# A change to a kernel

A Trainium2 kernel in Tile. Each change is traced through the code before it is run; then its result is given, and at the end why.

## The inputs

From the reference program:

~~~python
kernel_name = 'mk_flamingo_gated_d2_seqx_r8_d89b05'
~~~

The reference program's inputs, by name, type and shape:

~~~text
x: float32 [16, 64, 256]
ctx_2048: float32 [16, 64, 256]
mask_BxS2_ik0: int32 [16, 64]
g_xattn: float32 [2]
g_ffn: float32 [2]
L0_xattn_Wq: float32 [256, 256]
L0_xattn_bq: float32 [256]
L0_xattn_Wk: float32 [256, 256]
L0_xattn_bk: float32 [256]
L0_xattn_Wv: float32 [256, 256]
L0_xattn_bv: float32 [256]
L0_xattn_Wo: float32 [256, 256]
L0_xattn_bo: float32 [256]
L0_xattn_ln_gamma: float32 [256]
L0_xattn_ln_beta: float32 [256]
L0_xattn_residual_scale: float32 []
L0_ffn_rw1: float32 [256, 128]
L0_ffn_rw2: float32 [128, 8]
L0_ffn_w1: float32 [8, 256, 1024]
L0_ffn_b1: float32 [8, 1024]
L0_ffn_w2: float32 [8, 1024, 256]
L0_ffn_b2: float32 [8, 256]
L1_ffn_gate_weight: float32 [64, 256]
L1_ffn_inv_mapping: int32 [8, 8]
L1_ffn_mask_up_W: float32 [8, 256, 8]
L1_ffn_gate_W: float32 [8, 176, 256]
L1_ffn_gate_qa: float32 [8, 8, 8, 256]
L1_ffn_gate_qb: float32 [8, 8, 176, 8]
L1_ffn_gate_scale: float32 [8, 176]
L1_ffn_up_W: float32 [8, 176, 256]
L1_ffn_up_qa: float32 [8, 8, 8, 256]
L1_ffn_up_qb: float32 [8, 8, 176, 8]
L1_ffn_up_scale: float32 [8, 176]
L1_ffn_down_W: float32 [8, 256, 176]
L1_ffn_down_qa: float32 [8, 8, 8, 176]
L1_ffn_down_qb: float32 [8, 8, 256, 8]
L1_ffn_down_scale: float32 [8, 256]
L1_ffn_sh_gate_W: float32 [352, 256]
L1_ffn_sh_up_W: float32 [352, 256]
L1_ffn_sh_down_W: float32 [256, 352]
~~~

## The kernel

This version passes the check below. Parts that the changes do not touch are left out, as marked.

~~~python
from contextlib import ExitStack
import numpy as np
import concourse.bass as bass
import concourse.tile as tile
from concourse import mybir
from concourse.bass import ts
from concourse.masks import make_identity
from concourse._compat import with_exitstack
F32 = mybir.dt.float32
I32 = mybir.dt.int32
AF = mybir.ActivationFunctionType
ALU = mybir.AluOpType
AX = mybir.AxisListType
PSUM = bass.MemoryType.PSUM
DRAM = bass.MemoryType.DRAM
P = 128
B, S, H = 16, 64, 256
NT = B * S
NJ = NT // P
NB = NT // 512
NH, HD = 16, 16
HP = NH // 2
E0, I0 = 8, 1024
NM = I0 // P
E1, F1, K1, R1, I1 = 64, 8, 8, 8, 176
IC = I1 // 2
KR = K1 * R1
ISH = 352
SH = [(0, 128), (128, 128), (256, 96)]
LIM = 1.0e4
EPS = 1e-5
BIG = 3.0e38
WA_G, WA_U, WA_A, WA_QG, WA_QU, WA_N = 0, 352, 704, 960, 1136, 1312
WD_D, WD_A, WD_N = 0, 512, 640
WS_N = 2 * I1 + H
I2 = I1 - P
IB = 64 + I2
X_G, X_U, X_B, X_A, X_H = 0, 128, 256, 368, 496
X_Q, X_QB, X_N = 992, 1120, 1232
D_1, D_A1, D_2, D_A2, D_N = 0, 256, 320, 576, 640
CAP = NT + P
FW = 4
XG = 10
HX = H + 1
class Plan:
    def __init__(self, short):
        self.short = short
        self.ntl = 20 if short else E0 + 2 * NT // P
        self.nfirst = 14 if short else E0 + NT // P
        self.more = self.ntl - E0
        self.groups = [(0, 2), (2, 4), (4, 6), (6, 8)] if short else [(0, 4), (4, 8)]
        self.tag = "s" if short else "g"
@with_exitstack
def flamingo(ctx: ExitStack, tc: tile.TileContext, a, out):
    nc = tc.nc
    flag = ctx.enter_context(tc.tile_pool(name="flag", bufs=1))
    wrong = flag.tile([P, 1], I32, tag="wrong", name="wrong")
    network(tc, a, out, Plan(True), wrong)
    again = nc.values_load(wrong[0:1, 0:1], min_val=0, max_val=1)
    with tc.If(again != 0):
        network(tc, a, out, Plan(False), None)
@with_exitstack
def network(ctx: ExitStack, tc: tile.TileContext, a, out, plan, wrong):
    nc = tc.nc
    v, g, s, pe = nc.vector, nc.gpsimd, nc.scalar, nc.tensor
    const = ctx.enter_context(tc.tile_pool(name="const", bufs=1))
    per = ctx.enter_context(tc.tile_pool(name="per", bufs=1))
    sm = ctx.enter_context(tc.tile_pool(name="sm", bufs=3))
    ps_mm = ctx.enter_context(tc.tile_pool(name="ps_mm", bufs=4, space=PSUM))
    ps_o = ctx.enter_context(tc.tile_pool(name="ps_o", bufs=2, space=PSUM))
    ps_x = ctx.enter_context(tc.tile_pool(name="ps_x", bufs=1, space=PSUM))
    def mm():
        return ps_mm.tile([P, 512], F32, tag="mm", name="mm")
    def po():
        return ps_o.tile([P, 512], F32, tag="po", name="po")
    rt = ctx.enter_context(tc.tile_pool(name="rt", bufs=1))
    dram = ctx.enter_context(tc.tile_pool(name="dram", bufs=1, space=DRAM))
    front = ctx.enter_context(ExitStack())
    x = [per.tile([P, H], F32, tag=f"x{j}", name=f"x{j}") for j in range(NJ)]
    wa = front.enter_context(tc.tile_pool(name="wa", bufs=1))
    ctxT = wa.tile([P, 2, NT], F32, tag="ctxT", name="ctxT")
    wts = {}
    def attention_weights(n, dma):
        wts[n] = t = wa.tile([P, 2, H], F32, tag=n, name=n)
        dma(t, a[n].rearrange("(k p) o -> p k o", p=P))
    def tokens(q, dma):
        for j in range(4 * q, 4 * q + 4):
            dma(x[j], a["x"][ts(j, P), :])
    def context(q):
        for k in range(2):
            nc.sync.dma_start(ctxT[:, k, ts(q, 512)], a["ctxT"][ts(k, P), ts(q, 512)])
    bqk = wa.tile([P, 4], F32, tag="bqk", name="bqk")
    bv = wa.tile([P, P], F32, tag="bv", name="bv")
# ... lines 94 to 104 left out
    ident = const.tile([P, P], F32, tag="ident", name="ident")
    make_identity(nc, ident)
    mhalf = const.tile([P, 1], F32, tag="mhalf", name="mhalf")
    g.memset(mhalf, -0.5)
    neg = const.tile([P, 1], F32, tag="neg", name="neg")
    g.memset(neg, -40000.0)
    ones = const.tile([P, P], F32, tag="ones", name="ones")
    g.memset(ones, 1.0)
    cst = const.tile([P, a["cst"].shape[1]], F32, tag="cst", name="cst")
    nc.sync.dma_start(cst, a["cst"])
    m8, rev8, iota, umask = cst[:, 0:8], cst[:, 8:16], cst[:, 16:17], cst[:, 17:81]
    m8q = const.tile([P, 8], F32, tag="m8q", name="m8q")
    v.tensor_scalar(m8q, m8, 0.25, None, ALU.mult)
    sc = const.tile([P, 5], F32, tag="sc", name="sc")
    nc.sync.dma_start(sc, a["scal"].to_broadcast([P, 5]))
    tg = const.tile([P, 4], F32, tag="tg", name="tg")
    s.activation(tg, sc[:, 1:5], AF.Tanh)
    tgx0, tgx1, tgf0, tgf1 = (tg[:, i : i + 1] for i in range(4))
    rs = const.tile([P, 1], F32, tag="rs", name="rs")
    v.tensor_scalar(rs, sc[:, 0:1], 0.0, 0.3, ALU.max, ALU.min)
    kept = tc.keep_in_program_order
    def layernorm(dsts, srcs, keep=False):
        n = len(srcs)
        mv = sm.tile([P, n, 2], F32, tag=f"mv{n}", name=f"mv{n}")
        rstd = sm.tile([P, n], F32, tag=f"rstd{n}", name=f"rstd{n}")
        for i, src in enumerate(srcs):
            st = sm.tile([P, 6], F32, tag="st", name="st")
# ... lines 132 to 139 left out
    def transposed(dst, tiles, keep=False):
        n = len(tiles)
        for c in range(2):
            p = mm()
            for i, t in enumerate(tiles):
                ins = pe.transpose(p[:, ts(i, P)], t[:, ts(c, P)], ident)
                if keep and c == i == 0:
                    kept(ins)
            s.copy(dst[:, c, :], p[:, : n * P])
    def store(j, src):
        nc.sync.dma_start(out[ts(j, P), :], src)
    xs = dram.tile([E0 * CAP + P, HX], F32, tag="xs", name="xs")
    ys = dram.tile([2 * NT + plan.ntl * P, H], F32, tag="ys", name="ys")
    rw1 = rt.tile([P, 2, P], F32, tag="rw1", name="rw1")
    nc.sync.dma_start(rw1, a["rw1"].rearrange("(k p) o -> p k o", p=P))
    rw2 = rt.tile([P, E0], F32, tag="rw2", name="rw2")
    nc.sync.dma_start(rw2, a["rw2"])
    tri = rt.tile([P, P], F32, tag="tri", name="tri")
    low = rt.tile([P, 2 * E0, 2 * E0], F32, tag="low", name="low")
    thr = rt.tile([P, 8], F32, tag="thr", name="thr")
    eidx = rt.tile([P, 2 * E0], F32, tag="eidx", name="eidx")
    erow = rt.tile([P, E0], F32, tag="erow", name="erow")
    til = rt.tile([P, plan.more], F32, tag="til", name="til")
    spare = rt.tile([P, plan.ntl], F32, tag="spare", name="spare")
    def router_constants():
        def count(t, pattern, base=0, up=0):
            g.iota(t, pattern, base=base, channel_multiplier=up, allow_small_or_imprecise_dtypes=True)
# ... lines 167 to 177 left out
    masks = rt.tile([P, NJ, 2, E0], F32, tag="masks", name="masks")
    lg = rt.tile([P, NJ, E0], F32, tag="lg", name="lg")
    top = rt.tile([P, NJ, 2], F32, tag="top", name="top")
    low1 = rt.tile([P, E0], F32, tag="low1", name="low1")
    upto = rt.tile([P, len(plan.groups), E0], F32, tag="upto", name="upto")
    puts = []
    mk = rt.tile([P, NJ, 2], F32, tag="mk", name="mk")
    own = rt.tile([P, len(plan.groups), 2, E0], F32, tag="own", name="own")
    bad = rt.tile([P, 1], F32, tag="bad", name="bad")
    srow = rt.tile([P, NJ, 2], I32, tag="srow", name="srow")
    fr = front.enter_context(tc.tile_pool(name="fr", bufs=1))
    xna = fr.tile([P, 2, NJ, HX], F32, tag="xna", name="xna")
    xn0 = [[xna[:, k, j] for j in range(NJ)] for k in range(2)]
    def router(q):
        j0, j1 = plan.groups[q]
        js, nj = slice(j0, j1), j1 - j0
        def t4(n, *shape):
            return fr.tile([P, *(shape or (nj, E0))], F32, tag=f"{n}{nj}", name=n)
        def col(t):
            return t.unsqueeze(2).to_broadcast([P, nj, E0])
# ... lines 198 to 210 left out
        px = ps_x.tile([P, 2, 512], F32, tag="px", name="px")
# ... lines 212 to 247 left out
        def send(j, k):
            put = g.indirect_dma_start(
                out=xs,
                out_offset=bass.IndirectOffsetOnAxis(ap=srow[:, j, k : k + 1], axis=0),
                in_=xn0[k][j],
                in_offset=None,
            )
            if plan.short:
                kept(put)
            tc.declare_no_dep(put.ins, group="put" + plan.tag, reason="rows of their own")
            tc.add_to_no_dep_group("put" + plan.tag, put.ins)
# ... lines 259 to 262 left out
    def router_weights():
        d, z = fr.tile([P, NJ, E0], F32, tag="rd", name="rd"), fr.tile([P, NJ, 2], F32, tag="rz", name="rz")
        v.tensor_tensor(d, lg, top[:, :, 0].unsqueeze(2).to_broadcast([P, NJ, E0]), ALU.subtract)
        v.tensor_tensor(z, top, top[:, :, 0].unsqueeze(2).to_broadcast([P, NJ, 2]), ALU.subtract)
        s.activation(d, d, AF.Exp)
        s.activation(z, z, AF.Exp)
        zz = fr.tile([P, NJ], F32, tag="rzz", name="rzz")
        v.tensor_reduce(zz, d, AX.X, ALU.add)
        v.reciprocal(zz, zz)
        v.tensor_tensor(mk, z, zz.unsqueeze(2).to_broadcast([P, NJ, 2]), ALU.mult)
    with ExitStack() as st:
        wk = st.enter_context(tc.tile_pool(name="wk", bufs=2))
        tmp = st.enter_context(tc.tile_pool(name="tmp", bufs=2))
        rows = wa.tile([P, 3, H], F32, tag="rows", name="rows")
        for i in range(3):
            nc.sync.dma_start(rows[:, i, :], a["rows"][i : i + 1, :].to_broadcast([P, H]))
        mi = wa.tile([P, B], I32, tag="mi", name="mi")
        nc.sync.dma_start(mi, a["maskT"])
        mf = wa.tile([P, B], F32, tag="mf", name="mf")
        v.tensor_copy(mf, mi)
        att = wa.tile([P, B], F32, tag="att", name="att")
        v.tensor_scalar(att, mf, 0.5, None, ALU.is_gt)
        nb = wa.tile([P, B], F32, tag="nb", name="nb")
        v.tensor_scalar(nb, att, -1.0, 50.0, ALU.add, ALU.mult)
        zero = wa.tile([P, 4 * HX], F32, tag="zero", name="zero")
# ... lines 288 to 291 left out
        def zeros(n=None):
            for d, w in fills[:n]:
                kept(nc.sync.dma_start(d.rearrange("(p i) d -> p (i d)", p=P), zero[:, :w]))
            del fills[:n]
        def general():
            def clean(dst, src, n):
                fin = tmp.tile([P, 512], F32, tag="fin", name="fin")[:, :n]
                lo = tmp.tile([P, 512], F32, tag="lo", name="lo")[:, :n]
                hi = tmp.tile([P, 512], F32, tag="hi", name="hi")[:, :n]
                v.tensor_scalar(fin, src, 0.0, 0.0, ALU.mult, ALU.is_equal)
                v.tensor_scalar(lo, src, 0.0, -LIM, ALU.min, ALU.max)
                v.tensor_scalar(hi, src, 0.0, LIM, ALU.max, ALU.min)
                v.tensor_tensor(dst, lo, hi, ALU.add)
                v.copy_predicated(dst, fin.bitcast(I32), src)
            zeros()
            router_constants()
            for q in range(NB):
                js = range(4 * q, 4 * q + 4)
                tok = ts(q, 512)
                atT = wk.tile([P, 2, 512], F32, tag="atT", name="atT")
                for c in range(2):
                    clean(atT[:, c, :], ctxT[:, c, tok], 512)
                kT = wk.tile([P, 2, 512], F32, tag="kT", name="kT")
                for i in range(2):
# ... lines 316 to 318 left out
                    raw = tmp.tile([P, 512], F32, tag="raw", name="raw")
                    s.activation(raw, p, AF.Identity, bias=bqk[:, 2 + i : 3 + i])
                    clean(kT[:, i, :], raw, 512)
                V = wk.tile([P, 8, HP, 2, 17], F32, tag="V", name="V")
# ... lines 323 to 325 left out
                for u in range(2):
# ... lines 327 to 338 left out
                    raw = tmp.tile([P, 512], F32, tag="raw", name="raw")
# ... lines 340 to 342 left out
                    vc = tmp.tile([P, 512], F32, tag="vc", name="vc")
# ... lines 344 to 351 left out
                xns = [tmp.tile([P, H], F32, tag="xn", name="xn", bufs=4) for j in js]
                layernorm(xns, [x[j] for j in js])
                for xn in xns:
                    ht = wk.tile([P, H], F32, tag="ht", name="ht", bufs=4)
                    clean(ht, xn, H)
                    hts.append(ht)
                hT = wk.tile([P, 2, 512], F32, tag="hT", name="hT")
                transposed(hT, hts)
                qT = wk.tile([P, 2, 512], F32, tag="qT", name="qT")
                for i in range(2):
# ... lines 362 to 364 left out
                    raw = tmp.tile([P, 512], F32, tag="raw", name="raw")
                    s.activation(raw, p, AF.Identity, bias=bqk[:, i : i + 1])
                    clean(qT[:, i, :], raw, 512)
                def scores(jj):
                    qb = wk.tile([P, 2, HP, P], F32, tag="qb", name="qb")
                    for i, eng in ((0, v), (1, g)):
                        eng.tensor_tensor(
                            qb[:, i],
                            qT[:, i, ts(jj, P)].unsqueeze(1).to_broadcast([P, HP, P]),
                            m8q.unsqueeze(2).to_broadcast([P, HP, P]),
                            ALU.mult,
                        )
                    exs = []
                    for b2 in range(2):
                        bl = 2 * jj + b2
                        b = 8 * q + bl
                        p = mm()
                        for i in range(2):
                            pe.matmul(
                                p[64 * i : 64 * i + 64, :],
                                kT[:, i, ts(bl, S)],
                                qb[:, i, :, ts(b2, S)],
                                start=True,
                                stop=True,
                            )
                        hi = tmp.tile([P, 512], F32, tag="shi", name="shi")
                        lo = tmp.tile([P, 512], F32, tag="slo", name="slo")
                        v.tensor_scalar(hi, p, 0.0, 50.0, ALU.max, ALU.min)
                        v.tensor_scalar(lo, p, 0.0, -50.0, ALU.min, ALU.max)
                        g.tensor_tensor(hi, hi, lo, ALU.add)
                        ex = tmp.tile([P, HP, S], F32, tag="ex", name="ex", bufs=4)
                        s.activation(
                            ex.rearrange("p h q -> p (h q)"), hi, AF.Exp, bias=nb[:, b : b + 1], scale=att[:, b : b + 1]
                        )
                        exs.append(ex)
                    return exs
                def attend(jj, exs):
# ... lines 402 to 414 left out
                    z = sm.tile([P, NH], F32, tag="z", name="z")
                    z2 = sm.tile([P, NH], F32, tag="z2", name="z2")
# ... lines 417 to 421 left out
                    cx = tmp.tile([P, H], F32, tag="cx", name="cx")
# ... lines 423 to 428 left out
                    cxT = tmp.tile([P, 2, P], F32, tag="cxT", name="cxT")
# ... lines 430 to 433 left out
                    d0 = tmp.tile([P, H], F32, tag="d0", name="d0")
                    v.tensor_tensor(d0, pd[:, :H], rows[:, 0, :], ALU.add)
                    d1 = tmp.tile([P, H], F32, tag="d1", name="d1")
                    clean(d1, d0, H)
                    v.tensor_scalar(d1, d1, rs, None, ALU.mult)
                    d2 = tmp.tile([P, H], F32, tag="d2", name="d2")
# ... lines 440 to 448 left out
                for piece in router(q):
                    pass
                for put, *jk in puts:
                    put(*jk)
                puts.clear()
            router_weights()
        def short():
            tgg = wa.tile([P, H], F32, tag="tgg", name="tgg")
            v.tensor_scalar(tgg, rows[:, 1, :], tgx0, rs, ALU.mult, ALU.mult)
            tgb = wa.tile([P, H], F32, tag="tgb", name="tgb")
            v.tensor_scalar(tgb, rows[:, 2, :], tgx0, None, ALU.mult)
            rs2 = wa.tile([P, 1], F32, tag="rs2", name="rs2")
            v.tensor_tensor(rs2, rs, rs, ALU.mult)
            kq = wa.tile([P, 8], F32, tag="kq", name="kq")
            dmv = wa.tile([P, NJ, 2], F32, tag="dmv", name="dmv")
# ... lines 464 to 466 left out
            qp = spreads.enter_context(tc.tile_pool(name="qp", bufs=NB))
            qbs = [qp.tile([P, 2, HP, 512], F32, tag="qb", name="qb") for q in range(NB)]
            def projected(dst, w, src, b, n):
                for i in range(2):
                    p = mm()
                    for k in range(2):
                        pe.matmul(p, wts[w][:, k, ts(i, P)], src(k), start=k == 0, stop=k == 1)
                    s.activation(dst[:, i, :], p, AF.Identity, bias=bqk[:, b + i : b + i + 1])
                    junk = tmp.tile([P, 512], F32, tag="junk", name="junk")
                    s.activation(
                        junk, p, AF.Square, bias=bqk[:, b + i : b + i + 1], accum_out=kq[:, n + i : n + i + 1]
                    )
            def keys_of(q):
                kTs[q] = wk.tile([P, 2, 512], F32, tag="kT", name="kT")
                projected(kTs[q], "WkT", lambda k: ctxT[:, k, ts(q, 512)], 2, 4 * q)
            def values_of(q):
                V = Vs[q]
# ... lines 484 to 503 left out
            def normed_of(q):
                hs[q] = [wk.tile([P, H], F32, tag="h", name="h", bufs=8) for i in range(4)]
                layernorm(hs[q], x[4 * q : 4 * q + 4])
                for j in range(4 * q, 4 * q + 4):
                    g.tensor_tensor(x[j], x[j], tgb, ALU.add)
            def queries_of(q):
                hT = wk.tile([P, 2, 512], F32, tag="hT", name="hT")
                transposed(hT, hs[q])
                qTs[q] = wk.tile([P, 2, 512], F32, tag="qT", name="qT")
                projected(qTs[q], "WqT", lambda k: hT[:, k, :], 0, 4 * q + 2)
            exs, cxs, cts = {}, {}, {}
            att4 = wa.tile([P, B], F32, tag="att4", name="att4")
            v.tensor_scalar(att4, att, 0.25, None, ALU.mult)
            def spread(q):
                for h in range(HP):
                    r = ts(h, HD)
                    kept(nc.sync.dma_start(qbs[q][r, :, h, :], qTs[q][r, :, :]))
            def scores(j):
                exs[j] = ex = tmp.tile([P, 2, 512], F32, tag="ex", name="ex", bufs=3)
                for b2 in range(2):
                    b = 2 * j + b2
                    p = mm()
                    for i in range(2):
                        pe.matmul(
                            p[64 * i : 64 * i + 64, :],
                            kTs[j // 4][:, i, ts(b % 8, S)],
                            qbs[j // 4][:, i, :, ts(b % 8, S)],
                            start=True,
                            stop=True,
                        )
                    s.activation(ex[:, b2, :], p, AF.Exp, bias=nb[:, b : b + 1], scale=att4[:, b : b + 1])
                v.tensor_scalar(ex, ex, 1.0 / e50, e50, ALU.max, ALU.min)
            def attend(j):
# ... lines 537 to 548 left out
                z = sm.tile([P, NH], F32, tag="z", name="z")
                v.reciprocal(z, pav[:, :, 16])
                cxs[j] = cx = tmp.tile([P, H], F32, tag="cx", name="cx")
# ... lines 552 to 557 left out
            def turned(j):
                cts[j] = cxT = tmp.tile([P, 2, P], F32, tag="cxT", name="cxT")
                p = mm()
                cx = cxs.pop(j)
                for c in range(2):
                    pe.transpose(p[:, ts(c, P)], cx[:, ts(c, P)], ident)
                s.copy(cxT.rearrange("p c t -> p (c t)"), p[:, :H])
            def result(j):
# ... lines 566 to 570 left out
                st6 = sm.tile([P, 6], F32, tag="st", name="st")
                v.bn_stats(st6, pd)
                v.bn_aggr(dmv[:, j, :], st6)
                r = sm.tile([P, 1], F32, tag="r", name="r")
# ... lines 575 to 578 left out
                d2 = tmp.tile([P, H], F32, tag="d2", name="d2")
                v.scalar_tensor_tensor(d2, pd, dmv[:, j, 0:1], tgg, ALU.subtract, ALU.mult)
                v.scalar_tensor_tensor(x[j], d2, r, x[j], ALU.mult, ALU.add)
            for q in range(NB):
                Vs[q] = V = wk.tile([P, 8, HP, 2, 17], F32, tag="V", name="V")
# ... lines 584 to 603 left out
            def send(n):
                for put, *jk in puts[:n]:
                    put(*jk)
                del puts[:n]
# ... lines 608 to 612 left out
            def go(pieces):
                for i in pieces:
                    if isinstance(i, tuple):
                        send(*i)
                    else:
                        next(r[i])
            with tc.manual_schedule(engines={mybir.EngineType.PE}):
                for j in range(NJ + 2):
                    if j < NJ:
# ... lines 622 to 633 left out
            okk = wa.tile([P, 8], F32, tag="okk", name="okk")
            v.tensor_scalar(okk, kq, 1.0e30, None, ALU.is_lt)
            okd = wa.tile([P, NJ], F32, tag="okd", name="okd")
# ... lines 637 to 645 left out
    ck = ctx.enter_context(tc.tile_pool(name="ck", bufs=2))
    ct = ctx.enter_context(tc.tile_pool(name="ct", bufs=2))
    gr = ctx.enter_context(tc.tile_pool(name="gr", bufs=1))
    mg = rt.tile([P, NJ, 2], F32, tag="mg", name="mg", bufs=1)
    future = umask.bitcast(I32).unsqueeze(1).to_broadcast([P, NH, S])
    vs, xns, exs = {}, {}, {}
    def values(q):
        vs[q] = t = ck.tile([P, 8, HP, 34], F32, tag="V", name="V", bufs=1)
        nc.sync.dma_start(t, a["v1"][:, ts(q, 8)])
    kb = ck.tile([P, 2, 8, 2 * P], F32, tag="kb", name="kb", bufs=1)
    def cleared_keys(c):
        g.memset(kb[:, c], 0.0)
    def keys(j):
        for h in range(8):
            r = ts(h, HD)
            nc.sync.dma_start(
                kb[r, :, h, :],
                a["ctxT"].rearrange("(c p) t -> p c t", p=P)[r, :, j * P : (j + 2) * P],
            )
    yks = {}
    def outputs(q):
        for k in range(2):
            yks[q, k] = yk = ct.tile([P, 4, H], F32, tag=f"yk{k}", name=f"yk{k}", bufs=1)
            r = NT * k + 512 * q
            nc.sync.dma_start(yk, ys[r : r + 512, :].rearrange("(j p) d -> p j d", p=P))
    def normed(j):
        xns[j] = t = ct.tile([P, H], F32, tag="xn", name="xn", bufs=5)
        layernorm([t], [x[j]])
    def attention_inputs(q):
        for j in range(4 * q, 4 * q + 4):
            for k in range(2):
                v.scalar_tensor_tensor(x[j], yks[q, k][:, j % 4, :], mg[:, j, k : k + 1], x[j], ALU.mult, ALU.add)
            normed(j)
    def turned(j, dst):
        p = mm()
        xn = xns.pop(j)
        for c in range(2):
            pe.transpose(p[:, ts(c, P)], xn[:, ts(c, P)], ident)
        s.copy(dst, p[:, :H].rearrange("p (c t) -> p c t", c=2))
    qTs, eTs, pas = {}, {}, {}
    def queries(j):
        qTs[j] = qT = ct.tile([P, 2, P], F32, tag="qT", name="qT", bufs=3)
        turned(j, qT)
    def scores(j):
        qT = qTs.pop(j)
        p = ps_x.tile([P, 2, 512], F32, tag="px", name="px")
        for c in range(2):
            for b2 in range(2):
                o = P * (j % 2) + S * b2
                pe.matmul(
                    p[64 * b2 : 64 * b2 + 64, c, :],
                    qT[:, c, ts(b2, S)],
                    kb[:, c, :, o : o + S],
                    start=True,
                    stop=True,
                )
        pv = p.rearrange("p c (h k) -> p (c h) k", k=S)
        v.copy_predicated(pv, future, neg.unsqueeze(1).to_broadcast([P, NH, S]))
        mx = sm.tile([P, NH], F32, tag="mx", name="mx")
        v.tensor_reduce(mx, pv, AX.X, ALU.max)
        exs[j] = ex = ct.tile([P, NH, S], F32, tag="ex", name="ex", bufs=3)
        v.tensor_tensor(ex, pv, mx.unsqueeze(2).to_broadcast([P, NH, S]), ALU.subtract)
        s.activation(ex, ex, AF.Exp, scale=0.25)
    def folded(j, c):
        p = mm()
        for h in range(4):
            o = 8 * c + 2 * h
            pe.transpose(p[:, ts(h, P)], exs[j][:, o : o + 2, :].rearrange("p h k -> p (h k)"), ident)
        eTs[j, c] = eT = ct.tile([P, 4, P], F32, tag="eT", name="eT")
        s.copy(eT.rearrange("p h q -> p (h q)"), p)
    def attend(j, c):
# ... lines 717 to 732 left out
        z = sm.tile([P, NH], F32, tag="z", name="z")
        v.reciprocal(z, pav[:, :, 16])
        cx = ct.tile([P, H], F32, tag="cx", name="cx")
# ... lines 736 to 743 left out
    gw = gr.tile([P, 2, E1], F32, tag="gw", name="gw")
    nc.sync.dma_start(gw, a["gwT"].rearrange("(k p) e -> p k e", p=P))
    shg = gr.tile([P, 2, ISH], F32, tag="shg", name="shg")
    nc.sync.dma_start(shg, a["shgT"].rearrange("(k p) i -> p k i", p=P))
    shu = gr.tile([P, 2, ISH], F32, tag="shu", name="shu")
    nc.sync.dma_start(shu, a["shuT"].rearrange("(k p) i -> p k i", p=P))
    shd = gr.tile([P, 3, H], F32, tag="shd", name="shd")
    for n, (i0, w) in enumerate(SH):
        nc.sync.dma_start(shd[:w, n, :], a["shdT"][i0 : i0 + w, :])
    ii = gr.tile([E1, E1], I32, tag="ii", name="ii")
    nc.sync.dma_start(ii, a["inv"].to_broadcast([E1, E1]))
    inv = gr.tile([E1, E1], F32, tag="inv", name="inv")
    neg64 = gr.tile([E1, E1], F32, tag="neg64", name="neg64")
# ... lines 757 to 760 left out
    slot = gr.tile([E1, E1], F32, tag="slot", name="slot")
    v.tensor_scalar(slot, inv, iota[:E1, :], None, ALU.is_equal)
    xT, sT, scl = {}, {}, {}
    sTd = [dram.tile([E1, 512], F32, tag=f"sTd{q}", name=f"sTd{q}") for q in range(NB)]
    pls = {}
    def gate_inputs(j):
        q, i = divmod(j, 4)
        if i == 0:
            xT[q] = gr.tile([P, 2, 512], F32, tag=f"xT{q}", name=f"xT{q}")
        turned(j, xT[q][:, :, ts(i, P)])
    def logits(j):
        q, i = divmod(j, 4)
        if i == 0:
            pls[q] = po()
        for k in range(2):
            pe.matmul(pls[q][:, ts(i, E1)], xT[q][:, k, ts(i, P)], gw[:, k, :], start=k == 0, stop=k == 1)
    def gate(q):
        def big(n, w=E1):
            return gr.tile([P, 4, w], F32, tag=n, name=n)
        def col(t, w, k):
            return t.unsqueeze(2).to_broadcast([P, w, k])
        plv = pls[q][:, : 4 * E1].rearrange("p (j e) -> p j e", e=E1)
        z = sm.tile([P, 4], F32, tag="z4", name="z4")
# ... lines 784 to 793 left out
        for i in range(4):
            top = sm.tile([P, 8], F32, tag="top", name="top")
# ... lines 796 to 803 left out
        wT = gr.tile([E1, 512], F32, tag="wT", name="wT", bufs=1)
# ... lines 805 to 813 left out
        sl = gr.tile([P, 4 * F1], F32, tag=f"scl{q}", name=f"scl{q}")
# ... lines 815 to 820 left out
        z = sm.tile([P, 4 * F1], F32, tag="z32", name="z32")
        v.tensor_reduce(z, sk, AX.X, ALU.max)
        v.tensor_tensor(sk, sk, col(z, 4 * F1, K1), ALU.subtract)
        s.activation(so, so, AF.Exp)
        yield
        v.tensor_reduce(z, sk, AX.X, ALU.add)
        v.reciprocal(z, z)
        v.tensor_tensor(sk, sk, col(z, 4 * F1, K1), ALU.mult)
        yield
        p = mm()
        for i in range(4):
            pe.transpose(p[:E1, ts(i, P)], so[:, i, :], ident)
        t = gr.tile([P, 512], F32, tag=f"sT{q}", name=f"sT{q}")
# ... lines 834 to 838 left out
    with ExitStack() as st:
        fw = st.enter_context(tc.tile_pool(name="fw", bufs=FW, side="right", reuse_waits="tile"))
        wk = st.enter_context(tc.tile_pool(name="fk", bufs=1, side="right"))
        hp = st.enter_context(tc.tile_pool(name="fh", bufs=2, side="right"))
        tmp = st.enter_context(tc.tile_pool(name="ft", bufs=3, side="right"))
        def fk(n, *shape, dt=F32):
            return wk.tile([P, *shape], dt, tag=n, name=n)
# ... lines 846 to 891 left out
        has, done = fk("has", plan.more, 2 * E0), fk("done", plan.more, 2 * E0)
# ... lines 893 to 911 left out
        def col(k):
            return mk[:, :, k].unsqueeze(2).to_broadcast([P, NJ, E0])
# ... lines 914 to 924 left out
        def weights(t):
            if t < E0:
                e = slice(t, t + 1)
            else:
                e = bass.ds(nc.sync.value_load(eti[0:1, t - E0 : t - E0 + 1], min_val=0, max_val=E0 - 1), 1)
            w1 = fw.tile([P, 2, I0], F32, tag="w1", name="w1")
            nc.sync.dma_start(w1, a["w1"].rearrange("e (k p) i -> e p k i", p=P)[e])
            b1 = fw.tile([P, NM], F32, tag="b1", name="b1")
            nc.sync.dma_start(b1, a["b1T"][:, e, :])
            w2 = fw.tile([P, NM, H], F32, tag="w2", name="w2")
            nc.sync.dma_start(w2, a["w2"].rearrange("e (m p) d -> e p m d", p=P)[e])
            packs[t] = w1, b1, w2
        def rows(t):
            xg = tmp.tile([P, HX], F32, tag="xg", name="xg", bufs=XG + 2)
            if t < E0:
                nc.sync.dma_start(xg, xs[CAP * t : CAP * t + P, :])
            else:
                r = nc.sync.value_load(xrow[0:1, t - E0 : t - E0 + 1], min_val=0, max_val=E0 * CAP)
                nc.sync.dma_start(xg, xs[bass.ds(r, P), :])
            tiles[t] = xg
        def fetch(t):
            xg = tiles[t]
            to = tmp.tile([P, 1], F32, tag="to", name="to", bufs=8)
            v.tensor_scalar(to, xg[:, H:], 0.0, spare[:, t : t + 1], ALU.is_equal, ALU.mult)
            yrow = tmp.tile([P, 1], I32, tag="yrow", name="yrow", bufs=8)
            v.scalar_tensor_tensor(yrow, xg[:, H:], -1.0, to, ALU.add, ALU.add)
            p = mm()
            for c in range(2):
                pe.transpose(p[:, ts(c, P)], xg[:, ts(c, P)], ident)
            xt = tmp.tile([P, 2, P], F32, tag="xt", name="xt")
            v.tensor_copy(xt.rearrange("p c t -> p (c t)"), p[:, :H])
            tiles[t] = xt, yrow
        hts = {}
        def up(t):
            xt, (w1, b1, w2) = tiles[t][0], packs[t]
            hts[t] = ht = hp.tile([P, NM, P], F32, tag="ht", name="ht")
            for m4 in range(2):
                p = mm()
                for i in range(4):
                    m = 4 * m4 + i
                    for k in range(2):
                        pe.matmul(p[:, ts(i, P)], w1[:, k, ts(m, P)], xt[:, k, :], start=k == 0, stop=k == 1)
                    s.activation(ht[:, m, :], p[:, ts(i, P)], AF.Gelu, bias=b1[:, m : m + 1])
                yield
        def down(t):
            ht, w2, (xt, yrow) = hts.pop(t), packs.pop(t)[2], tiles.pop(t)
            p = po()
            for m in range(NM):
                pe.matmul(p[:, :H], ht[:, m, :], w2[:, m, :], start=m == 0, stop=m == NM - 1)
                if m == NM // 2 - 1:
                    yield
            y = tmp.tile([P, H], F32, tag="y", name="y", bufs=5)
            v.tensor_copy(y, p[:, :H])
            put = g.indirect_dma_start(
                out=ys, out_offset=bass.IndirectOffsetOnAxis(ap=yrow, axis=0), in_=y, in_offset=None
            )
            tc.declare_no_dep(put.ins, group="ret" + plan.tag, reason="rows of their own")
            tc.add_to_no_dep_group("ret" + plan.tag, put.ins)
            if t < E0:
                nc.sync.dma_start(cr[t : t + 1, :], y[0:1, :])
            yield
        def constants(js):
            for j in js:
                p = mm()
                pe.transpose(p[: 2 * E0, :P], coef[:, j].rearrange("p k e -> p (k e)"), ident)
                cT = tmp.tile([2 * E0, P], F32, tag="cT", name="cT")
                s.copy(cT, p[: 2 * E0, :P])
                p = po()
                pe.matmul(p[:, :H], cT, cr, start=True, stop=True)
                v.scalar_tensor_tensor(x[j], p[:, :H], tgf0, x[j], ALU.mult, ALU.add)
        between = {
            7: [lambda: cleared_keys(0)],
            8: [lambda: cleared_keys(1)],
            9: [lambda: constants(range(0, 4)), lambda: values(0)],
            10: [lambda: constants(range(4, 8)), lambda: keys(0)],
            plan.nfirst - 1: [lambda: outputs(0), lambda: attention_inputs(0)],
        }
        for t in range(FW):
            weights(t)
        b2c = wk.tile([P, 2, 2 * E0], F32, tag="b2c", name="b2c")
        g.memset(b2c, 0.0)
        for k in range(2):
            nc.sync.dma_start(b2c[:, k, E0:], a["b2T"][ts(k, P), :])
        cr = wk.tile([2 * E0, H], F32, tag="cr", name="cr")
        p = mm()
        for k in range(2):
            pe.transpose(p[: 2 * E0, ts(k, P)], b2c[:, k, :], ident)
        s.copy(cr, p[: 2 * E0, :H])
        for t in range(XG):
            rows(t)
        fetch(0)
        fetch(1)
        def both(work):
            for _ in work:
                pass
        both(up(0))
        t = plan.ntl - 4
        for t in range(plan.ntl - 4):
            fetch(t + 2)
            both(up(t + 1))
            both(down(t))
            if t + XG < plan.ntl:
                rows(t + XG)
            if t + FW < plan.ntl:
                weights(t + FW)
            for f in between.get(t, ()):
                f()
        with tc.manual_schedule(engines={mybir.EngineType.PE}):
            t = plan.ntl - 4
            fetch(t + 2)
            queries(0)
            queries(1)
            u = up(t + 1)
            next(u)
            scores(0)
            next(u)
            d = down(t)
            next(d)
            scores(1)
            keys(2)
            next(d)
            fetch(t + 3)
            queries(2)
            folded(0, 0)
            u = up(t + 2)
            next(u)
            attend(0, 0)
            folded(0, 1)
            scores(2)
            next(u)
            attend(0, 1)
            queries(3)
            d = down(t + 1)
            next(d)
            folded(1, 0)
            scores(3)
            next(d)
            attend(1, 0)
            folded(1, 1)
            u = up(t + 3)
            next(u)
            attend(1, 1)
            folded(2, 0)
            next(u)
            attend(2, 0)
            folded(2, 1)
            d = down(t + 2)
            next(d)
            attend(2, 1)
            folded(3, 0)
            next(d)
            attend(3, 0)
            folded(3, 1)
            for j in range(3):
                gate_inputs(j)
            attend(3, 1)
            d = down(t + 3)
            next(d)
            for j in range(3):
                logits(j)
            next(d)
            gate_inputs(3)
            logits(3)
        values(1)
        outputs(1)
        keys(4)
    with ExitStack() as st:
        wk = st.enter_context(tc.tile_pool(name="gk", bufs=1, side="right", reuse_waits="tile"))
        wp = st.enter_context(tc.tile_pool(name="gw", bufs=3, side="right", reuse_waits="tile"))
        hp = st.enter_context(tc.tile_pool(name="gh", bufs=5, side="right", reuse_waits="tile"))
        steps = [(q, f) for q in range(NB) for f in range(F1)]
        acc = [wk.tile([P, H], F32, tag=f"acc{j}", name=f"acc{j}") for j in range(NJ)]
        wxs = [wk.tile([P, X_N], F32, tag=f"wx{i}", name=f"wx{i}") for i in range(3)]
        for t in wxs:
            for o in (X_B, X_H + X_B, X_QB):
                g.memset(t[:, o + I2 : o + 64], 0.0)
        packs = {}
        def weights(n):
            q, f = steps[n]
            wx = wxs[n % 3]
            src = a["wx"][f]
            dst = wx[:, : 2 * X_H].rearrange("p (k c) -> p k c", k=2)
            for at, o, ob in ((WA_G, X_G, X_B), (WA_U, X_U, X_B + 64)):
                t = src[:, at : at + 2 * I1].rearrange("p (k i) -> p k i", k=2)
                nc.sync.dma_start(dst[:, :, o : o + P], t[:, :, :P])
                nc.sync.dma_start(dst[:, :, ob : ob + I2], t[:, :, P:])
            nc.sync.dma_start(dst[:, :, X_A:], src[:, WA_A:WA_QG].rearrange("p (k i) -> p k i", k=2))
            for h, at, ob in ((slice(0, KR), WA_QG, X_QB), (slice(KR, P), WA_QU, X_QB + 64)):
                nc.sync.dma_start(wx[h, X_Q:X_QB], src[h, at : at + P])
                nc.sync.dma_start(wx[:, ob : ob + I2], src[:, at + P : at + I1])
            wd = wp.tile([P, D_N], F32, tag="wd", name="wd", bufs=5)
            src = a["wd"][f]
            for o, at, w in ((0, WD_D, H), (D_A1, WD_A, KR)):
                nc.sync.dma_start(wd[:IC, o : o + w], src[:, at : at + w])
                nc.sync.dma_start(wd[IC:, o : o + w], src[: P - IC, at + w : at + 2 * w])
                nc.sync.dma_start(wd[64:IB, D_2 + o : D_2 + o + w], src[P - IC :, at + w : at + 2 * w])
            nc.sync.dma_start(wd[:KR, D_2:D_A2], a["wb"][f, :, :H])
            wm = wp.tile([P, P], F32, tag="wm", name="wm")
            for c in range(2):
                nc.sync.dma_start(wm[E1 * c : E1 * c + E1], a["wb"][f, :, H + c * P : H + c * P + P])
            ws = wp.tile([P, WS_N], F32, tag="ws", name="ws")
            nc.sync.dma_start(ws, a["ws"][f : f + 1, :].to_broadcast([P, WS_N]))
            for h, o in ((slice(0, KR), 0), (slice(KR, P), I1)):
                g.tensor_tensor(wx[h, X_Q:X_QB], wx[h, X_Q:X_QB], ws[h, o : o + P], ALU.mult)
                ob = X_QB + 64 * (o > 0)
                g.tensor_tensor(wx[:, ob : ob + I2], wx[:, ob : ob + I2], ws[:, o + P : o + I1], ALU.mult)
            g.tensor_tensor(wd[:KR, D_2:D_A2], wd[:KR, D_2:D_A2], ws[:KR, 2 * I1 :], ALU.mult)
            packs[n] = wx, wd, wm
        def shared(q):
            sh = wk.tile([P, 3, 512], F32, tag="sh", name="sh")
            for n, (i0, w) in enumerate(SH):
                pg, pu = mm(), mm()
                for p, wt in ((pg, shg), (pu, shu)):
                    for k in range(2):
                        pe.matmul(p[:w, :], wt[:, k, i0 : i0 + w], xT[q][:, k, :], start=k == 0, stop=k == 1)
                    if n == 2 and p is pg:
                        s.activation(sh[:w, n, :], pg[:w, :], AF.Silu)
                        yield
                if n < 2:
                    s.activation(sh[:w, n, :], pg[:w, :], AF.Silu)
                yield
                v.tensor_tensor(sh[:w, n, :], pu[:w, :], sh[:w, n, :], ALU.mult)
            for i in range(4):
                p = po()
                for n, (i0, w) in enumerate(SH):
                    pe.matmul(p[:, :H], sh[:w, n, ts(i, P)], shd[:w, n, :], start=n == 0, stop=n == 2)
                s.copy(acc[4 * q + i], p[:, :H])
                yield
        wrs, xes, h1s, d2s = {}, {}, {}, {}
        def factors(n):
            q, f = steps[n]
            wrs[n] = wr = hp.tile([P, 512], F32, tag="wr", name="wr")
            for i in range(2):
                nc.sync.dma_start(
                    wr[KR * i : KR * i + KR],
                    sTd[q][K1 * f : K1 * f + K1, :].unsqueeze(1).to_broadcast([K1, R1, 512]),
                )
        def inputs(n):
            q, f = steps[n]
            wm = packs[n][2]
            xes[n] = xe = hp.tile([P, 2, 512], F32, tag="xe", name="xe", bufs=2)
            p = ps_x.tile([P, 2, 512], F32, tag="px", name="px")
            for c in range(2):
                h = slice(E1 * c, E1 * c + E1)
                ins = pe.matmul(p[:, c, :], wm[h, :], sT[q][h, :], start=True, stop=True)
                if n:
                    kept(ins)
            v.tensor_tensor(xe, p, xT[q], ALU.add)
        def up(n):
            wx, wd, wm = packs[n]
            wr, xe = wrs[n], xes.pop(n)
            def part(p, o, w):
                for k in range(2):
                    pe.matmul(p[:w], wx[:, k * X_H + o : k * X_H + o + w], xe[:, k, :], start=k == 0, stop=False)
            pa = mm()
            for k in range(2):
                o = k * X_H + X_A
                pe.matmul(pa, wx[:, o : o + P], xe[:, k, :], start=k == 0, stop=k == 1)
            aw = hp.tile([P, 512], F32, tag="aw", name="aw", bufs=2)
            v.tensor_tensor(aw, pa, wr, ALU.mult)
            pg, pu, pb = mm(), mm(), mm()
            part(pg, X_G, P)
            part(pu, X_U, P)
            part(pb, X_B, IB)
            for p, h in ((pg, slice(0, KR)), (pu, slice(KR, P))):
                kept(pe.matmul(p, wx[h, X_Q:X_QB], aw[h, :], start=False, stop=True))
            if n + 1 < len(steps) and steps[n + 1][0] == steps[n][0]:
                inputs(n + 1)
            kept(pe.matmul(pb[:IB], wx[:, X_QB:], aw, start=False, stop=True))
            h1s[n] = h1 = hp.tile([P, 512], F32, tag="h1", name="h1")
            d2s[n] = d2 = hp.tile([P, 512], F32, tag="d2", name="d2")
            s.activation(h1, pg, AF.Silu)
            v.tensor_tensor(h1, pu, h1, ALU.mult)
            s.activation(d2[64:IB], pb[:I2], AF.Silu)
            v.tensor_tensor(d2[64:IB], pb[64:IB], d2[64:IB], ALU.mult)
        def low(ns):
            p = mm()
            for i, n in enumerate(ns):
                wd = packs[n][1]
                kept(pe.matmul(p[KR * i : KR * i + KR], wd[:, D_A1:D_2], h1s[n], start=True, stop=False))
            for i, n in enumerate(ns):
                wd, d = packs[n][1], d2s[n][64:IB, :]
                kept(pe.matmul(p[KR * i : KR * i + KR], wd[64:IB, D_A2:], d, start=False, stop=True))
            for i, n in enumerate(ns):
                h = slice(KR * i, KR * i + KR)
                v.tensor_tensor(d2s[n][:KR], p[h], wrs.pop(n)[h], ALU.mult)
        def down(n):
            q, f = steps[n]
            wd = packs.pop(n)[1]
            h1, d2 = h1s.pop(n), d2s.pop(n)
            for i in range(4):
                j = 4 * q + i
                p = po()
                pe.matmul(p[:, :H], h1[:, ts(i, P)], wd[:, D_1:D_A1], start=True, stop=False)
                pe.matmul(p[:, :H], d2[:IB, ts(i, P)], wd[:IB, D_2:D_A2], start=False, stop=True)
                o = i * F1 + f
                v.scalar_tensor_tensor(acc[j], p[:, :H], scl[q][:, o : o + 1], acc[j], ALU.mult, ALU.add)
                if f == F1 - 1:
                    v.scalar_tensor_tensor(x[j], acc[j], tgf1, x[j], ALU.mult, ALU.add)
                    store(j, x[j])
        gate1 = gate(1)
        def attention(j):
            for c in range(2):
                folded(j, c)
            for c in range(2):
                attend(j, c)
        def router_inputs():
            for j in range(4, 8):
                gate_inputs(j)
            for j in range(4, 8):
                logits(j)
        between = {
            0: [lambda: queries(4), lambda: queries(5), lambda: scores(4)],
            1: [lambda: scores(5), lambda: keys(6), lambda: queries(6)],
            2: [lambda: attention(4), lambda: scores(6), lambda: queries(7)],
            3: [lambda: attention(5), lambda: scores(7)],
            4: [lambda: attention(6)],
            5: [lambda: attention(7)],
            6: [router_inputs, lambda: next(gate1), lambda: next(gate1), lambda: next(gate1)],
            7: [lambda: next(gate1), lambda: next(gate1)],
        }
        weights(0)
        with tc.manual_schedule(engines={mybir.EngineType.PE, mybir.EngineType.DVE, mybir.EngineType.Activation}):
            gate0, sh0 = gate(0), shared(0)
            next(gate0)
            next(sh0)
            next(sh0)
            next(gate0)
            next(sh0)
            next(gate0)
            next(sh0)
            next(gate0)
            next(sh0)
            next(sh0)
            next(gate0)
            for _ in sh0:
                pass
            factors(0)
            inputs(0)
        attention_inputs(1)
        weights(1)
        for n, (q, f) in enumerate(steps):
            if n + 2 < len(steps):
                weights(n + 2)
            if n + 1 < len(steps) and n + 1 != F1:
                factors(n + 1)
            if n == F1:
                for _ in shared(1):
                    pass
                factors(n)
                inputs(n)
            up(n)
            if n > 1:
                down(n - 2)
            if f % 2:
                low((n - 1, n))
            for fn in between.get(n, ()):
                fn()
        for n in range(len(steps) - 2, len(steps)):
            down(n)
def _arrays(i):
    perm = np.array([(2 * hp + q) * HD + d for q in range(2) for hp in range(HP) for d in range(HD)])
    tok = np.ascontiguousarray
    ctx = i["ctx_2048"]
    f4 = np.float32
    r = {}
    r["x"] = i["x"].reshape(NT, H)
    r["ctxT"] = ctx.reshape(NT, H).T
    cst = np.zeros((P, 81), f4)
    p = np.arange(P)
    cst[:, 0:8] = p[:, None] // 16 == np.arange(8)
    cst[:, 8:16] = 8 - np.arange(8)
    cst[:, 16] = p
    cst[:, 17:81] = np.arange(S) > (p % S)[:, None]
    r["cst"] = cst
    r["scal"] = np.concatenate([i["L0_xattn_residual_scale"].reshape(1), i["g_xattn"], i["g_ffn"]]).reshape(1, 5)
    for n in ("Wq", "Wk", "Wv"):
        r[n + "T"] = i["L0_xattn_" + n].T[:, perm]
    r["WoT"] = i["L0_xattn_Wo"].T
    r["bqk"] = np.concatenate([i["L0_xattn_" + n][perm].reshape(2, P) for n in ("bq", "bk")]).T
    r["bv"] = i["L0_xattn_bv"][perm].reshape(2, P)
    r["rows"] = np.stack([i["L0_xattn_" + n] for n in ("bo", "ln_gamma", "ln_beta")])
    r["maskT"] = np.concatenate([i["mask_BxS2_ik0"].T] * 2)
    for n in ("rw1", "rw2", "w1", "w2"):
        r[n] = i["L0_ffn_" + n]
    r["b1T"] = i["L0_ffn_b1"].reshape(E0, NM, P).transpose(2, 0, 1)
    r["b2T"] = i["L0_ffn_b2"].T
    v1 = np.zeros((2, S, B, HP, 2, 17), f4)
    ck = ctx.reshape(B, S, HP, 2, HD)
    for q in range(2):
        v1[q, :, :, :, q, :HD] = ck[:, :, :, q].transpose(1, 0, 2, 3)
        v1[q, :, :, :, q, HD] = 1
    r["v1"] = v1.reshape(P, B, HP, 34)
    j = {n[7:]: t for n, t in i.items() if n.startswith("L1_ffn_")}
    r["gwT"] = j["gate_weight"].T
    r["inv"] = j["inv_mapping"].reshape(1, E1)
    r["shgT"], r["shuT"], r["shdT"] = j["sh_gate_W"].T, j["sh_up_W"].T, j["sh_down_W"].T
    rep = np.zeros((F1, K1, F1, 2, K1, R1), f4)
    for f in range(F1):
        for k in range(K1):
            rep[f, k, f, :, k, :] = 1
    r["rep"] = rep.reshape(E1, F1, 2 * KR)
    def halves(t):
        n = t.shape[1]
        return t.transpose(0, 2, 1).reshape(F1, 2, P, n).transpose(0, 2, 1, 3).reshape(F1, P, 2 * n)
    wx = np.zeros((F1, P, WA_N), f4)
    wx[:, :, WA_G:WA_U] = halves(j["gate_W"])
    wx[:, :, WA_U:WA_A] = halves(j["up_W"])
    qa = np.concatenate([j[n].reshape(F1, KR, H) for n in ("gate_qa", "up_qa")], 1)
    wx[:, :, WA_A:WA_QG] = halves(qa)
    wx[:, :KR, WA_QG:WA_QU] = j["gate_qb"].transpose(0, 1, 3, 2).reshape(F1, KR, I1)
    wx[:, KR:, WA_QU:WA_N] = j["up_qb"].transpose(0, 1, 3, 2).reshape(F1, KR, I1)
    r["wx"] = wx
    wd = np.zeros((F1, IC, WD_N), f4)
    for n, at, w in (("down_W", WD_D, H), ("down_qa", WD_A, KR)):
        t = j[n].reshape(F1, w, 2, IC).transpose(0, 3, 2, 1)
        wd[:, :, at : at + 2 * w] = t.reshape(F1, IC, 2 * w)
    r["wd"] = wd
    wb = np.zeros((F1, KR, 2 * H), f4)
    wb[:, :, :H] = j["down_qb"].transpose(0, 1, 3, 2).reshape(F1, KR, H)
    for f in range(F1):
        wb[f, f * K1 : (f + 1) * K1, H:] = j["mask_up_W"][f].T
    r["wb"] = wb
    r["ws"] = np.concatenate([j[n + "_scale"] for n in ("gate", "up", "down")], 1)
    return {n: tok(t) for n, t in r.items()}
def kernel(**inputs):
    import concourse.bacc as _bacc
    from concourse.bass_utils import run_bass_kernel_spmd as _run
    nc = _bacc.Bacc("TRN2", target_bir_lowering=False, num_devices=1)
    given = _arrays({n: np.asarray(t) for n, t in inputs.items()})
    arrays = {f"in_{n}_dram": t for n, t in given.items()}
    aps = {
        n: nc.dram_tensor(f"in_{n}_dram", t.shape, mybir.dt.from_np(t.dtype), kind="ExternalInput").ap()
        for n, t in given.items()
    }
    out = nc.dram_tensor("out_0_dram", (NT, H), F32, kind="ExternalOutput").ap()
    with tile.TileContext(nc) as tc:
        flamingo(tc, aps, out)
    r = _run(nc, [arrays], core_ids=[0])
    return r.results[0]["out_0_dram"].reshape(B, S, H)
~~~

## The check

Each version is built for the chip and then run in the instruction-level simulator with its race detector on. The run must end, and the outputs must be finite and agree with the reference within bounds. A version can fail by a data race, a semaphore race, a deadlock, NaN or inf, wrong values, a read of memory that it has not written, or a refusal by the build. The simulator fills memory that was never written with NaN and refuses most reads of bytes that still belong to an earlier tile. Tile gives a tile its slot at its first write; tiles of one tag take their slots in the order in which the code first writes them, while other ready work may be reordered; a deadlock over slots is found when the kernel is built. The race detector takes semaphore waits and drains, with what follows from them, as order. Queue order serves between TensorE's matmuls and transposes, except in the row-tile case below; on another engine it does not order a compute instruction's write after an earlier compute instruction's read, whatever the distance. It also counts as data races, when nothing orders them, two engines on one PSUM bank and 32-partition quadrant, reads included; two matmuls from different row tiles of one tiling mode into one bank and quadrant; and two Pool instructions in which different Q7 cores both read or both write the same 16 partitions, the cores being counted from each operand's start partition. A wait on an engine's compute instruction covers its earlier compute instructions. Most reads of SBUF or PSUM bytes last written under another tensor's name are refused, padding included.

## Change 1, to the kernel above

~~~diff
--- before.py
+++ after.py
@@ -1167,7 +1167,7 @@
             for c in range(2):
                 h = slice(E1 * c, E1 * c + E1)
                 ins = pe.matmul(p[:, c, :], wm[h, :], sT[q][h, :], start=True, stop=True)
-                if n:
+                if q * F1 != n:
                     kept(ins)
             v.tensor_tensor(xe, p, xT[q], ALU.add)
         def up(n):
@@ -1240,8 +1240,8 @@
             3: [lambda: attention(5), lambda: scores(7)],
             4: [lambda: attention(6)],
             5: [lambda: attention(7)],
-            6: [router_inputs, lambda: next(gate1), lambda: next(gate1), lambda: next(gate1)],
-            7: [lambda: next(gate1), lambda: next(gate1)],
+            6: [router_inputs, lambda: next(gate1)],
+            7: [lambda: next(gate1)],
         }
         weights(0)
         with tc.manual_schedule(engines={mybir.EngineType.PE, mybir.EngineType.DVE, mybir.EngineType.Activation}):
@@ -1269,10 +1269,18 @@
             if n + 1 < len(steps) and n + 1 != F1:
                 factors(n + 1)
             if n == F1:
-                for _ in shared(1):
-                    pass
-                factors(n)
-                inputs(n)
+                with tc.manual_schedule(engines={mybir.EngineType.PE}):
+                    sh1 = shared(1)
+                    next(sh1)
+                    next(gate1)
+                    next(gate1)
+                    for _ in range(3):
+                        next(sh1)
+                    next(gate1)
+                    for _ in sh1:
+                        pass
+                    factors(n)
+                    inputs(n)
             up(n)
             if n > 1:
                 down(n - 2)
~~~

### Trace

**Step 1. The hunks.**
- Hunk 1, in `inputs(n)`: `if n:` becomes `if q * F1 != n:`. The two `px` matmuls lose `kept` at n = 8 as well as at n = 0.
- Hunk 2, `between[6]` and `[7]`: five `next(gate1)` calls become two. This touches the `gr` tags of `gate`, sm tags `z4`, `top`, `z32`, `pls[1]` (tag `po`, 2 slots), tag `mm` (4 slots), `sTd[1]`, `sT1` and `scl1`.
- Hunk 3, n = 8: `shared(1)`, three `next(gate1)`, `factors(8)` and `inputs(8)` go into a PE-only `manual_schedule`. This touches `sh`, `acc[4..7]`, `mm`, `po`, `px`, `wr` and `xe`.

**Step 2. Does the generator count hold?** The old code had 3 + 2 = 5 calls of `next(gate1)`. The new code has 1 + 1 + 2 + 1 = 5. The block for q = 0 also calls `next(gate0)` five times, so the same pieces are traced and no `StopIteration` is added.

`shared` yields once for n = 0, once for n = 1, twice for n = 2 and four times in the output loop. Four `next(sh1)` calls reach the plain `yield` of n = 2, after the `pu` matmuls. `for _ in sh1` drains the rest. All five gate calls come before `factors(8)` and `inputs(8)`.

**Step 3. Which gate piece is which?** Much of `gate` is left out (lines 784–820, 834–838). Two yields are printed: one after `s.activation(so, so, AF.Exp)` and one after `v.tensor_tensor(sk, sk, col(z, ...), ALU.mult)`. The final `mm()` transposes and the `sT{q}` tile follow them. `inputs(0)` reads `sT[0]` after five calls, so five calls trace the writer of `sT[q]`. The same holds for q = 1, and `sTd[1]` and `scl[1]` get the same traced writers as before, ahead of `factors(8)` and `down(8)` at n = 10. No read moves ahead of its writer.

**Step 4. Can `pls[1]` starve tag `po`?** `logits(4)` takes `pls[1] = po()` in `between[6]`. Its readers go through `plv`, in left-out lines. The other printed `po` users from that point through n = 8 are:
- `down(5)` at n = 7;
- `shared(1)`'s output loop at n = 8;
- `down(6)` at n = 8.

Each of these tiles is written and then read at once, by `v.scalar_tensor_tensor(acc[j], p[:, :H], ...)` or `s.copy(acc[4 * q + i], p[:, :H])`. With one slot held by `pls[1]`, they cycle through the other one. By the output loop all five gate pieces are traced, so every reader of `pls[1]` precedes it. At worst the pipeline is thinner, and no cycle forms.

**Step 5. Can tag `mm` deadlock in the fixed PE order?** Four slots, traced in order:
- First `next(sh1)`: pg0 and pu0 are written and Silu reads pg0. pu0 stays live, because `v.tensor_tensor(sh[:w, n, :], pu[:w, :], ...)` is traced after the yield. One tile is held.
- Gate pieces 3 and 4: three slots are left for any `mm()` in left-out lines. Piece 4 is the printed VectorE normalisation if the printed yields are the third and fourth.
- Second call: pu0 is read, pg1 and pu1 are written, and pu1 is held.
- Third call: pu1 is read, pg2 is written and read by Silu.
- Fourth call: pu2 is written and held.
- Gate piece 5: `p = mm()` and four transposes, two tiles live. Its input `so` comes from VectorE and ScalarE work that does not need pu2.
- Drain: pu2 is read, then the `po` matmuls run.

A gate tile held across a yield would add to this. In the q = 0 block each gap between gate pieces 1 to 5 holds `shared` work of up to two `mm` tiles, with pu held across several gaps, and the new block asks no more of `shared` per gap. Gaps 1–2 and 2–3 are new cases, taken next.

**Step 6. Gaps 1–2 and 2–3.** Gap 1–2 now holds `weights(9)`, `up(7)`, `down(5)` and `low((6, 7))`. `up` takes pa, whose reader `aw` frees it, and then pg, pu and pb live together, three of four slots. If piece 1 held two `mm` tiles across its yield, this could lock. The printed start of `gate` works from `plv`, a `po` tile, and the old order put the same `up(7)` inside the gate, across gap 3–4. The printed lines show no `mm` tile held there. Gap 2–3 holds `weights(10)`, `factors(9)` and the first `shared` piece, which needs two `mm` slots, the same load as in the q = 0 block.

**Step 7. sm and gr tags across the longer gaps.** `z4`, `top` and `z32` appear only in `gate`. `up`, `down`, `low`, `shared`, `factors` and `weights` allocate nothing from `sm` or `gr`. The single-buffer `gr` tags were last used by gate(0), whose readers lie before n = 0 or do not depend on gate(1). `sh` (one slot) was freed by `shared(0)`'s output matmuls. No slot is contested.

**Step 8. `factors(9)` against the writer of `sTd[1]`.** The loop line `if n + 1 < len(steps) and n + 1 != F1: factors(n + 1)` runs before the `if n == F1` block. The trips give:
- n = 6: `factors(7)`, q = 0;
- n = 7: skipped;
- n = 8: n + 1 = 9 ≠ 8, so `factors(9)` is traced, with steps[9] = (1, 1), and it reads `sTd[1][8:16, :]`.

Who has written `sTd[1]` by then? In the old code all five pieces ran by `between[7]`. Now only two have run. This corrects step 3, which considered only `factors(8)`.

`sTd[q]` is `[E1, 512]`, the shape of `sT`'s rows. The printed tail transposes `so` into `p[:E1, ts(i, P)]` and makes `sT{q}`, and only lines 834–838 remain before the `with`. No printed line outside `gate` writes `sTd`.

There is another candidate. `wT` is `[E1, 512]` too, at line 804, but `sl` and `so` are formed after it, and `factors` wants the per-slot weights normalised over K1, that is `sk`, which is complete only at the line before the last printed yield. The transposed `so` exists only in the last piece, so the store to `sTd[1]` belongs to piece 5, which is now traced after `factors(9)`.

The DMA into `wr` is therefore traced before any write of `sTd[1]`. Tile orders the later store after this read, not before it. The read meets DRAM bytes of a tile that was never written.

**Step 9. Hunk 1.** At n = 8 the matmuls sit in the manual PE block, as at n = 0. They use row halves 0:64 and 64:128 and write `p[:, 0, :]` and `p[:, 1, :]`, which are 2 KiB each and so separate banks. No row-tile bank conflict arises. `sT[1]` is written by piece 5 beforehand.

**Step 10. Weighing.** Slot counts, generator counts and banks close. The fault in step 8 holds on every schedule: `factors(9)` reads `sTd[1]` rows 8–15 before the gate's last piece stores them. The read itself comes first. NaN in `wr`, `aw` and the outputs of tokens 512–1023 would only follow from it, and a refusal at build is less likely. The forecast is a failure by a read of unwritten memory.

Verdict before the run: it reads memory that it has not written, or goes out of bounds (chance of passing: 5 in 100).

### Result

The version produced NaN or inf.

~~~text
NonfiniteError: sTd1_1228 has 32768 nan elements, 100%
~~~

## Trying a fix

Step 8 found this fault: `sTd1_1228` is the DRAM tile `sTd[1]`. `factors(9)` reads it before gate piece 5. The repair must trace that read after all five pieces, so it moves below the `if n == F1` block.

~~~diff
--- before.py
+++ after.py
@@ -1267,6 +1267,4 @@
             if n + 2 < len(steps):
                 weights(n + 2)
-            if n + 1 < len(steps) and n + 1 != F1:
-                factors(n + 1)
             if n == F1:
                 with tc.manual_schedule(engines={mybir.EngineType.PE}):
@@ -1282,4 +1280,6 @@
                     factors(n)
                     inputs(n)
+            if n + 1 < len(steps) and n + 1 != F1:
+                factors(n + 1)
             up(n)
             if n > 1:
~~~

At n = 8 the gate's last piece now precedes `factors(8)` and `factors(9)`, so both reads find `sTd[1]` stored. At other n the block is skipped and the order is unchanged. Tag `wr` has five slots and `low((6, 7))` has released the earlier tiles, so two live ones fit. What remains is a slot deadlock from the moved read, or a race that the NaN hid in the manual block, where left-out gate lines interleave with `shared(1)`. The trace's slot counts make a slot deadlock unlikely. Chance of passing: 84 in 100.

The patched version passed the check.

The run confirms that `factors(9)` read `sTd[1]` too early and shows no slot deadlock, and no race behind the NaN; the patched version was not run on a chip. The patch cures the fault and keeps all three hunks, giving up only the early trace place of `factors(n + 1)` at n = 8. "after all five pieces" is more than is shown: the read needs only the piece that stores `sTd[1]`, and naming piece 5 guesses at left-out lines. Another repair would trace the gate calls above the read, up to and including the one that stores `sTd[1]`; a generator gives its pieces in order, so a later piece cannot be moved there alone.

## Why change 1 failed

The rule comes from the code and the check: Tile makes a read wait for writers traced before it, not after it, and the simulator fills memory that was never written with NaN. In the passing kernel all five `next(gate1)` calls ended in `between[7]`, so the same `factors(n + 1)` line was safe above the `if n == F1:` block. A chip would be harmed too: `wr` would take whatever those DRAM bytes held and scale `aw` and `d2s[n][:KR]` for tokens 512–1023 at f = 1.

The trace in hindsight. The cause was right, the reported form was not. Step 8 decided it. Step 10 is false in "The forecast is a failure by a read of unwritten memory", and the verdict with it: the result is NaN or inf, reported in `sTd1_1228` itself. Step 3's "No read moves ahead of its writer" is false, corrected in step 8. Step 8's "the store to `sTd[1]` belongs to piece 5" was inferred from left-out lines; the result shows only that it is among pieces 3–5. Step 5 is false in "holds `shared` work of up to two `mm` tiles": in the q = 0 block the two `shared` calls of gap 1–2 take four (pg and pu for n = 0 and n = 1). Its "asks no more of `shared` per gap" overlooks that gap 4–5 now holds three calls that take four `mm` tiles, where q = 0 had two calls of the output loop, which take none. Steps 3–7 rested partly on left-out `gate` lines; the failing version was built and the patched version passed, settling the slot doubts of steps 4–7.

To carry over. When pieces of a generator are moved later in a loop, list every read of what it produces, including prefetches such as `factors(n + 1)` that stand above the new position. In this check a DMA read of a wholly unwritten DRAM tile was reported as NaN in that tile.
